# Two-layer image state-space network with selective scans, gating and feed-forward blocks

A Trainium2 kernel in raw Bass, and a series of changes to it. Each change is traced through the code, then its result is given.

The kernel runs as a sequence of phases, each with its own program for SyncE, TensorE, ScalarE, VectorE and GpSimd, and passes activations between phases through DRAM scratch tensors. Most phases cut the 4096 tokens into eight chunks of 512 and handle them in pairs, with two buffer slots `s`. `scan0_phase` loops over three channel groups and a list of scan steps. `scan1_phase` takes the 16 states of each chunk in turn, with single buffers `q_a`, `q_b`, `q_c` and double buffers `bs`, `ub`, `h`, `g`. Semaphores order everything: many start two counts ahead through `lead`, so `done(i)` means step i is complete and `freed(i)` means step i - 2 is complete.

## The inputs

The reference program's inputs, by name, type and shape:

~~~text
x: float32 [4, 48, 64, 64]
L0_conv_in_w: float32 [96, 48]
L0_conv_in_b: float32 [96]
L0_conv_dw_w: float32 [96, 1, 3, 3]
L0_conv_dw_b: float32 [96]
L0_conv_x_proj_weight: float32 [4, 5, 96]
L0_conv_dt_projs_weight: float32 [4, 96, 3]
L0_conv_dt_projs_bias: float32 [4, 96]
L0_conv_A_logs: float32 [384, 1]
L0_conv_Ds: float32 [384]
L0_conv_ln_w: float32 [96]
L0_conv_ln_b: float32 [96]
L0_conv_out_w: float32 [48, 96]
L0_conv_out_b: float32 [48]
L0_ffn_W1: float32 [192, 48]
L0_ffn_b1: float32 [192]
L0_ffn_W2: float32 [48, 192]
L0_ffn_b2: float32 [48]
L1_conv_in_proj_w: float32 [192, 48]
L1_conv_conv2d_w: float32 [96, 1, 3, 3]
L1_conv_m_in_proj_w: float32 [192, 96]
L1_conv_m_conv1d_w: float32 [96, 1, 3]
L1_conv_m_conv1d_b: float32 [96]
L1_conv_m_x_proj_w: float32 [38, 96]
L1_conv_m_dt_proj_w: float32 [96, 6]
L1_conv_m_dt_proj_b: float32 [96]
L1_conv_m_A_log: float32 [96, 16]
L1_conv_m_D: float32 [96]
L1_conv_m_out_proj_w: float32 [96, 96]
L1_conv_out_proj_w: float32 [48, 96]
L1_ffn_W1: float32 [192, 48]
L1_ffn_b1: float32 [192]
L1_ffn_W2: float32 [48, 192]
L1_ffn_b2: float32 [48]
~~~

## The kernel

This version passes the check below. Parts that the changes do not touch are left out, as marked.

~~~python
from contextlib import ExitStack
import concourse.bass as bass
from concourse import mybir
F32 = mybir.dt.float32
BF16 = mybir.dt.bfloat16
F16 = mybir.dt.float16
F8 = mybir.dt.float8e5
ALU = mybir.AluOpType
ACT = mybir.ActivationFunctionType
B, C, H, W = 4, 48, 64, 64
T = H * W
DI = 96
K4 = 4
R0 = 3
NS = 16
R1 = 6
P = 128
J = DI // 32
ROWS = 8
CH = ROWS * W
NCH = T // CH
TC = 1024
NTC = T // TC
EPS5, EPS6 = 0, 1
HID = 4 * C
CIN = 113
LOG_EXP_SET, LOG_SET, SILU_SET = "natural_log_exp_and_others", "natural_log", "silu_and_others"
LEAD = 2
def done(i):
    return i + 1 + LEAD
def freed(i):
    return i + 1
def lead(eng, *sems):
    for sem in sems:
        eng.sem_inc(sem, LEAD)
def bcast(ap, n):
    return ap.unsqueeze(1).broadcast_to([ap.shape[0], n, ap.shape[1]])
class Mem:
    def __init__(self, nc, scope, sems):
        self.nc, self.scope, self.sems = nc, scope, sems
    def sb(self, name, shape, dtype=F32):
        return self.scope.enter_context(self.nc.sbuf_tensor(name, shape, dtype))
    def ps(self, name, shape, dtype=F32):
        return self.scope.enter_context(self.nc.psum_tensor(name, shape, dtype))
    def sem(self, name):
        handle = self.nc.alloc_semaphore(name=name)
        self.sems.append(handle)
        return handle
def weights_phase(nc, D, G, sems):
    with ExitStack() as scope:
# ... lines 51 to 86 left out
        def _(sp):
            for dst, src in loads:
                sp.dma_start(dst, src).then_inc(loaded, 16)
            sp.wait_ge(filled, 2)
            for y in (0, H + 1):
                sp.dma_start(D["xpad"][:, :, y, :].rearrange("b c w -> c b w"),
                             zero[0:C + 1, 0:B * W].rearrange("c (b w) -> c b w", b=B)).then_inc(stored, 16)
            sp.dma_start(D["xpad"][:, C, 1:H + 1, :].rearrange("b r w -> b (r w)"), one[:]).then_inc(stored, 16)
            sp.wait_ge(stored, 48)
            sp.nop(nofuse=True)
        @block.gpsimd
        def _(pool):
            nc.gpsimd.memset(zero[:], 0.0).then_inc(filled, 1)
            nc.gpsimd.memset(one[:], 1.0).then_inc(filled, 1)
        @block.scalar
        def _(act):
            act.preload_act_table_set(LOG_EXP_SET)
            act.wait_ge(loaded, 16 * len(loads))
            nc.scalar.activation(G["a1"][:], alog1[:], ACT.Exp).then_inc(alog_exp, 1)
        @block.tensor
        def _(pe):
            pe.wait_ge(loaded, 16 * len(loads))
            for j in range(J):
                last = nc.tensor.matmul(ps[:], out0[:, j, 0, :], lnb[:, j:j + 1], start=(j == 0), stop=(j == J - 1))
            last.then_inc(bias_mm, 1)
        @block.vector
        def _(dve):
            dve.wait_ge(loaded, 16 * len(loads))
            nc.vector.tensor_tensor(G["conv0"][:], bcast(in0[:], 6), dw0[:], ALU.mult).then_inc(made, 1)
            nc.vector.tensor_tensor(G["conv1"][:], bcast(in1[:], 6), dw1[:], ALU.mult).then_inc(made, 1)
            nc.vector.tensor_tensor(G["m_in_taps"][:], bcast(m_in[:], 3), c1w[:], ALU.mult).then_inc(made, 1)
            for j in range(J):
                nc.vector.tensor_scalar(G["out0"][:, j], out0[:, j], lnw[:, j:j + 1], None, ALU.mult).then_inc(made, 1)
            dve.wait_ge(bias_mm, 1)
            nc.vector.tensor_tensor(G["out0_bias"][:], ps[:], outb[:], ALU.add).then_inc(made, 1)
            for i in range(2):
                nc.vector.tensor_copy(G[f"w1_{i}"][:], wf[i][0][:], saturate=False).then_inc(made, 1)
                nc.vector.tensor_copy(G[f"w2_{i}"][:], wf[i][1][:], saturate=False).then_inc(made, 1)
                nc.vector.tensor_copy(b8[i][0][:], wf[i][2][:], saturate=False).then_inc(cast, 1)
                nc.vector.tensor_copy(b8[i][1][:], wf[i][3][:], saturate=False).then_inc(cast, 1)
            dve.wait_ge(cast, 4)
            for i in range(2):
                nc.vector.tensor_copy(G[f"b1_{i}"][:], b8[i][0][:]).then_inc(made, 1)
                nc.vector.tensor_copy(G[f"b2_{i}"][:], b8[i][1][:]).then_inc(made, 1)
            dve.wait_ge(alog_exp, 1)
            nc.vector.tensor_scalar(G["a1"][:], G["a1"][:], -1.0, None, ALU.mult).then_inc(made, 1)
class Norm:
    def __init__(self, nc, m, G, tag, eps, q, sq, rs):
# ... lines 135 to 144 left out
    def pe_var(self, pe, i, s):
        pe.wait_ge(self.squared, i + 1)
        for p in range(2):
            last = self.nc.tensor.matmul(self.q[s][:, 2 + p, :], self.G["omat"][:], self.sq[s][:, p, :],
                                         start=True, stop=True)
        last.then_inc(self.var, 1)
# ... lines 151 to 219 left out
def tokens(i):
    return bass.ds(i * CH, CH)
# ... lines 222 to 231 left out
def load_dense(sp, tile, src, i, sem):
    sp.dma_start(tile, src[:, :, tokens(i)].rearrange("b d t -> d b t")).then_inc(sem, 16)
# ... lines 234 to 243 left out
def norm_phase(nc, D, G, sems):
    with ExitStack() as scope:
# ... lines 246 to 253 left out
        def _(pool):
            for s in range(2):
                nc.gpsimd.memset(x[s][:], 0.0).then_inc(zeroed, 1)
        @block.sync
        def _(sp):
            sp.wait_ge(zeroed, 2)
            for s in range(2):
                sp.sem_inc(stored[s], 64)
                load_x(sp, x[s], D["x"], s, loaded[s])
            def step(i, s, more):
                if more:
                    sp.wait_ge(norm.centred, i + 1)
                    sp.nop(nofuse=True)
                    load_x(sp, x[s], D["x"], i + 2, loaded[s])
                sp.wait_ge(ready, done(i))
                sp.nop(nofuse=True)
                store_xn(sp, D["xpad"], xn[s], i, stored[s])
            chunk_pairs(sp, step)
            for s in range(2):
                sp.wait_ge(stored[s], (NCH // 2 + 1) * 64)
                sp.nop(nofuse=True)
        @block.tensor
        def _(pe):
            with pe.Fori(0, NCH // 2) as pair:
                i0 = 2 * pair
                for s in range(2):
                    pe.wait_ge(loaded[s], dma_done(i0 + s, s, 64))
                    pe.wait_ge(ready, freed(i0 + s))
                    norm.pe_centre(x[s], s)
                for s in range(2):
                    norm.pe_var(pe, i0 + s, s)
        @block.scalar
        def _(act):
            act.preload_act_table_set(LOG_EXP_SET)
            with act.Fori(0, NCH // 2) as pair:
                i0 = 2 * pair
                for s in range(2):
                    norm.act_square(act, i0 + s, s)
                for s in range(2):
                    norm.act_rstd(act, i0 + s, s)
        @block.vector
        def _(dve):
            lead(dve, ready)
            with dve.Fori(0, NCH // 2) as pair:
                i0 = 2 * pair
                for s in range(2):
                    dve.wait_ge(stored[s], dma_done(i0 + s, s, 64))
                    norm.dve_scale(dve, i0 + s, s, xn[s][:]).then_inc(ready, 1)
# ... lines 302 to 307 left out
def dma_done(i, s, n):
    return (i - s) * (n // 2) + n
# ... lines 310 to 328 left out
def conv0_phase(nc, D, G, sems):
    with ExitStack() as scope:
# ... lines 331 to 343 left out
        def _(pool):
            for s in range(2):
                nc.gpsimd.memset(cv[s][:], 0.0).then_inc(zeroed, 1)
        @block.sync
        def _(sp):
# ... lines 349 to 352 left out
            def step(i, s, more):
# ... lines 354 to 365 left out
                for part in range(3):
                    sp.dma_start(D["bc0"][part, :, tokens(i)], bc[s][64:DI, part, :]).then_inc(stored[s], 16)
            chunk_pairs(sp, step)
            for s in range(2):
# ... lines 370 to 372 left out
        def _(pe):
            lead(pe, conv, proj)
            with pe.Fori(0, NCH // 2) as pair:
                i0 = 2 * pair
                for s in range(2):
                    i = i0 + s
                    pe.wait_ge(loaded[s], dma_done(i, s, 32))
                    pe.wait_ge(left, freed(i))
                    pe.wait_ge(dt_out, freed(i))
                    conv_chunk(nc, q[s], G["conv0"], cv[s]).then_inc(conv, 1)
                for s in range(2):
                    pe.wait_ge(act_z, done(i0 + s))
                    for b in range(B):
                        last = nc.tensor.matmul(q[s][0:DI, 0, :], G["l0_xproj"][:, b, :], z[s][:, b, :],
                                                start=(b == 0), stop=(b == B - 1))
                    last.then_inc(proj, 1)
        @block.scalar
        def _(act):
            act.preload_act_table_set(SILU_SET)
            lead(act, act_z, dt_out, hi, mid)
            with act.Fori(0, NCH // 2) as pair:
                i0 = 2 * pair
                for s in range(2):
                    i = i0 + s
                    act.wait_ge(conv, done(i))
                    act.wait_ge(stored[s], dma_done(i, s, nst))
                    nc.scalar.activation(z[s][:], q[s][0:DI, :, :], ACT.Silu,
                                         bias=G["l0_dwb"][:, 0:1]).then_inc(act_z, 1)
                for s in range(2):
                    i = i0 + s
                    act.wait_ge(proj, done(i))
                    nc.scalar.activation(dt[s][:], q[s][0:B * K4 * R0, 0, :], ACT.Identity).then_inc(dt_out, 1)
                    nc.scalar.activation(bc[s][64:DI, 0, :], q[s][64:DI, 0, :], ACT.Identity).then_inc(hi, 1)
                for s in range(2):
                    act.wait_ge(left, done(i0 + s))
                    nc.scalar.activation(bc[s][64:DI, 1, :], rest[s][64:DI, :], ACT.Identity).then_inc(mid, 1)
        @block.vector
        def _(dve):
            lead(dve, left, lo)
            with dve.Fori(0, NCH // 2) as pair:
                i0 = 2 * pair
                for s in range(2):
                    i = i0 + s
                    dve.wait_ge(hi, done(i))
                    nc.vector.tensor_tensor(rest[s][64:DI, :], q[s][64:DI, 0, :], bc[s][64:DI, 0, :],
                                            ALU.subtract).then_inc(left, 1)
                for s in range(2):
                    dve.wait_ge(mid, done(i0 + s))
                    nc.vector.tensor_tensor(bc[s][64:DI, 2, :], rest[s][64:DI, :], bc[s][64:DI, 1, :],
                                            ALU.subtract).then_inc(lo, 1)
def scan0_phase(nc, D, G, sems):
    with ExitStack() as scope:
# ... lines 425 to 448 left out
        def _(sp):
            sp.wait_ge(filled, 2)
            sp.dma_start(dtx[0][0:48, :], D["dt0"]).then_inc(loaded, 16)
            for part in range(3):
                sp.dma_start(bcx[0][32 * part:32 * part + 32, :], D["bc0"][part]).then_inc(loaded, 16)
            sp.sem_inc(y_stored, 64)
            with sp.Fori(0, J) as j:
                sp.wait_ge(summed, j + LEAD)
                sp.nop(nofuse=True)
                for b in range(B):
                    sp.dma_start(zrow[32 * b:32 * b + 32, :], D["z0"][b, bass.ds(j * 32, 32), :]).then_inc(j_loaded, 16)
                sp.dma_start(wdt[:], D["l0_dt"][bass.ds(j, 1)].rearrange("o r k p -> (o r) k p")).then_inc(j_loaded, 16)
                sp.dma_start(a0[:], D["l0_alog"][bass.ds(j, 1)].rearrange("o p k -> (o p) k")).then_inc(j_loaded, 16)
                sp.dma_start(ds[:], D["l0_Ds"][bass.ds(j, 1)].rearrange("o p k -> (o p) k")).then_inc(j_loaded, 16)
                sp.wait_ge(summed, done(j))
                sp.nop(nofuse=True)
                for b in range(B):
                    sp.dma_start(D["y0"][b, bass.ds(j * 32, 32), :], yrow[32 * b:32 * b + 32, :]).then_inc(y_stored, 16)
            sp.wait_ge(y_stored, 64 * (J + 1))
            sp.nop(nofuse=True)
        @block.tensor
        def _(pe):
            lead(pe, dt_mm, b_mm, c_mm)
            pe.wait_ge(turned, 4)
            with pe.Fori(0, J) as j:
                pe.wait_ge(j_loaded, 112 * j + 112)
                for st, (k, col, back, c, sl) in enumerate(steps):
                    i, s = j * n + st, st % 2
                    pe.wait_ge(delta, freed(i))
                    for v in range(0, TC, CH):
                        last = nc.tensor.matmul(q_dt[s][:, v:v + CH], wdt[:, k, :],
                                                dtx[col][:, sl.start + v:sl.start + v + CH], start=True, stop=True)
                    last.then_inc(dt_mm, 1)
                    pe.wait_ge(driven, freed(i + 1))
                    for v in range(0, TC, CH):
                        last = nc.tensor.matmul(q_b[:, v:v + CH], G["selbc0"][:, k, :],
                                                bcx[col][:, sl.start + v:sl.start + v + CH], start=True, stop=True)
                    last.then_inc(b_mm, 1)
                    pe.wait_ge(read, freed(i + 1))
                    for v in range(0, TC, CH):
                        last = nc.tensor.matmul(q_c[:, v:v + CH], G["selbc0"][:, K4 + k, :],
                                                bcx[col][:, sl.start + v:sl.start + v + CH], start=True, stop=True)
                    last.then_inc(c_mm, 1)
        @block.scalar
        def _(act):
            act.preload_act_table_set(LOG_EXP_SET)
            lead(act, absd, expd, lnd, da_ready)
            with act.Fori(0, J) as j:
                act.wait_ge(j_loaded, 112 * j + 112)
                nc.scalar.activation(a0[:], a0[:], ACT.Exp).then_inc(a_exp, 1)
                act.wait_ge(summed, j + LEAD)
                nc.scalar.activation(zcol[:].rearrange("p (w h) -> p w h", w=W),
                                     zrow[:].rearrange("p (h w) -> p w h", h=H), ACT.Identity).then_inc(z_turned, 1)
                act.wait_ge(d_ready, j + 1)
                act.wait_ge(y_stored, 64 * j + 64)
                nc.scalar.activation(yrow[:], zrow[:], ACT.Identity, scale=dsum[:, 0:1]).then_inc(y_begun, 1)
                act.wait_ge(a_ready, j + 1)
                for st in range(n + 1):
                    if st < n:
                        i, s = j * n + st, st % 2
                        act.wait_ge(dt_mm, done(i))
                        act.wait_ge(delta, freed(i))
                        nc.scalar.activation(sp_l[s][:], q_dt[s][:], ACT.Abs).then_inc(absd, 1)
                        act.wait_ge(absd, done(i))
                        nc.scalar.activation(sp_l[s][:], sp_l[s][:], ACT.Exp, scale=-1.0).then_inc(expd, 1)
                        act.wait_ge(expd, done(i))
                        nc.scalar.activation(sp_l[s][:], sp_l[s][:], ACT.Ln, bias=G["eps"][:, 2:3]).then_inc(lnd, 1)
                    if st > 0:
                        i, s = j * n + st - 1, (st - 1) % 2
                        act.wait_ge(delta, done(i))
                        act.wait_ge(scanned, freed(i))
                        nc.scalar.activation(da[s][:], dl[s][:], ACT.Exp,
                                             scale=a0[:, steps[st - 1][0]:steps[st - 1][0] + 1]).then_inc(da_ready, 1)
        @block.vector
        def _(dve):
            lead(dve, delta, driven, scanned, read, summed)
            with dve.Fori(0, J) as j:
                dve.wait_ge(j_loaded, 112 * j + 112)
                nc.vector.reduce_sum(dsum[:], ds[:], mybir.AxisListType.X).then_inc(d_ready, 1)
                dve.wait_ge(a_exp, j + 1)
                nc.vector.tensor_scalar(a0[:], a0[:], -1.0, None, ALU.mult).then_inc(a_ready, 1)
                for st in range(n + 1):
                    if st < n:
                        i, s = j * n + st, st % 2
                        dve.wait_ge(lnd, done(i))
                        dve.wait_ge(da_ready, freed(i))
                        dve.wait_ge(u_ready, freed(i))
                        nc.vector.scalar_tensor_tensor(dl[s][:], q_dt[s][:], 0.0, sp_l[s][:], ALU.max,
# ... lines 537 to 592 left out
def back0_phase(nc, D, G, sems):
    with ExitStack() as scope:
# ... lines 595 to 607 left out
        def _(pool):
            for s in range(2):
                nc.gpsimd.memset(x[s][:], 0.0).then_inc(zeroed, 1)
# ... lines 611 to 638 left out
        def _(pe):
            lead(pe, mean, var, proj)
            with pe.Fori(0, NCH // 2) as pair:
                i0 = 2 * pair
                for s in range(2):
                    pe.wait_ge(loaded[s], dma_done(i0 + s, s, 128))
                    pe.wait_ge(xn_ready, freed(i0 + s))
                    for j in range(J):
                        last = nc.tensor.matmul(q[s][:, 0, :], G["o96"][:], y[s][:, j, :], start=(j == 0), stop=(j == J - 1))
# ... lines 648 to 667 left out
                for s in range(2):
                    ffn.pe_out(pe, i0 + s, s)
                for s in range(2):
                    pe.wait_ge(ffn.done, i0 + s + 1)
                    norm.pe_centre(x[s], s)
                for s in range(2):
                    norm.pe_var(pe, i0 + s, s)
        @block.scalar
        def _(act):
            act.preload_act_table_set(LOG_EXP_SET)
            lead(act, squared, log, rstd)
            with act.Fori(0, NCH // 2) as pair:
                i0 = 2 * pair
                for s in range(2):
                    act.wait_ge(centred, done(i0 + s))
                    nc.scalar.activation(ysq[s][:], y[s][:], ACT.Square).then_inc(squared, 1)
                for s in range(2):
                    act.wait_ge(var, done(i0 + s))
                    nc.scalar.activation(yrs[s][:], q[s][:, 1, :], ACT.Ln, bias=G["eps"][:, 0:1]).then_inc(log, 1)
                    act.wait_ge(log, done(i0 + s))
                    nc.scalar.activation(yrs[s][:], yrs[s][:], ACT.Exp, scale=-0.5).then_inc(rstd, 1)
                for s in range(2):
                    ffn.norm.act_square(act, i0 + s, s)
# ... lines 691 to 701 left out
        def _(dve):
            lead(dve, centred, normed, x1, xn_ready)
            with dve.Fori(0, NCH // 2) as pair:
                i0 = 2 * pair
                for s in range(2):
                    dve.wait_ge(mean, done(i0 + s))
                    nc.vector.tensor_tensor(y[s][:], y[s][:], bcast(q[s][:, 0, :], J), ALU.subtract).then_inc(centred, 1)
                for s in range(2):
                    dve.wait_ge(rstd, done(i0 + s))
                    nc.vector.tensor_tensor(y[s][:], y[s][:], bcast(yrs[s][:], J), ALU.mult).then_inc(normed, 1)
                for s in range(2):
                    dve.wait_ge(proj, done(i0 + s))
                    nc.vector.scalar_tensor_tensor(x[s][:], q[s][:, 2:4, :], G["out0_bias"][:, 0:1], x[s][:], ALU.add,
                                                   ALU.add).then_inc(x1, 1)
                for s in range(2):
                    ffn.dve_quantise(dve, i0 + s, s)
                for s in range(2):
                    ffn.dve_hidden(dve, i0 + s, s)
                for s in range(2):
                    ffn.dve_out(dve, i0 + s, s, x[s][:])
                for s in range(2):
                    dve.wait_ge(stored_n[s], dma_done(i0 + s, s, 64))
                    norm.dve_scale(dve, i0 + s, s, xn[s][:]).then_inc(xn_ready, 1)
def front1_phase(nc, D, G, sems):
    with ExitStack() as scope:
# ... lines 727 to 737 left out
        def _(pool):
            for s in range(2):
                nc.gpsimd.memset(cv[s][:], 0.0).then_inc(zeroed, 1)
            nc.gpsimd.memset(xa[1][:], 0.0).then_inc(zeroed, 1)
# ... lines 742 to 766 left out
        def _(pe):
            lead(pe, conv, gate_mm, xm_mm, z_mm)
            with pe.Fori(0, NCH // 2) as pair:
                i0 = 2 * pair
                for s in range(2):
                    pe.wait_ge(loaded[s], dma_done(i0 + s, s, 32))
                    pe.wait_ge(z_ready, freed(i0 + s))
                    conv_chunk(nc, q[s], G["conv1"], cv[s]).then_inc(conv, 1)
                for s in range(2):
# ... lines 776 to 787 left out
                    last.then_inc(xm_mm, 1)
                for s in range(2):
                    pe.wait_ge(xm_ready, done(i0 + s))
                    for b in range(B):
                        last = nc.tensor.matmul(q[s][0:DI, b, :], G["l1_min_z"][:], xa[s][:, b, 2:2 + CH],
                                                start=True, stop=True)
                    last.then_inc(z_mm, 1)
        @block.scalar
        def _(act):
            act.preload_act_table_set(SILU_SET)
            lead(act, xa_ready, gate, xm_ready, z_ready)
            with act.Fori(0, NCH // 2) as pair:
                i0 = 2 * pair
                for s in range(2):
                    act.wait_ge(conv, done(i0 + s))
                    act.wait_ge(tail, done(i0 + s) - 1)
                    act.wait_ge(z_mm, freed(i0 + s))
                    nc.scalar.activation(xa[s][:, :, 2:2 + CH], q[s][0:DI, :, :], ACT.Silu).then_inc(xa_ready, 1)
                for s in range(2):
                    act.wait_ge(gate_mm, done(i0 + s))
                    act.wait_ge(stored[s], dma_done(i0 + s, s, 48))
                    nc.scalar.activation(gt[s][:], q[s][0:DI, :, :], ACT.Silu).then_inc(gate, 1)
                for s in range(2):
                    act.wait_ge(xm_mm, done(i0 + s))
                    nc.scalar.activation(xm[s][:], q[s][0:DI, :, :], ACT.Silu,
                                         bias=G["l1_c1b"][:, 0:1]).then_inc(xm_ready, 1)
                for s in range(2):
                    act.wait_ge(z_mm, done(i0 + s))
                    nc.scalar.activation(sz[s][:], q[s][0:DI, :, :], ACT.Silu).then_inc(z_ready, 1)
        @block.vector
        def _(dve):
            dve.wait_ge(zeroed, 3)
            lead(dve, tail)
            with dve.Fori(0, NCH // 2) as pair:
                i0 = 2 * pair
                for s in range(2):
                    dve.wait_ge(xm_mm, freed(i0 + s))
                    dve.wait_ge(xa_ready, done(i0 + s) - 1)
                    nc.vector.tensor_copy(xa[s][:, :, 0:2], xa[1 - s][:, :, CH:CH + 2]).then_inc(tail, 1)
def drive1_phase(nc, D, G, sems):
    with ExitStack() as scope:
# ... lines 829 to 842 left out
        def _(sp):
            for s in range(2):
                sp.sem_inc(stored[s], nst)
                load_pack(sp, xm[s], D["xm1"], s, loaded[s])
            def step(i, s, more):
                sp.wait_ge(lo, done(i))
                sp.nop(nofuse=True)
                for part in range(3):
                    sp.dma_start(D["bc1"][part, :, tokens(i)], bc[s][:, part, :]).then_inc(stored[s], 16)
                sp.wait_ge(delta, done(i))
                sp.nop(nofuse=True)
                store_pack(sp, D["delta1"], dl[s], i, stored[s])
                sp.wait_ge(driven, done(i))
                sp.nop(nofuse=True)
                store_pack(sp, D["du1"], du[s], i, stored[s])
                if more:
                    load_pack(sp, xm[s], D["xm1"], i + 2, loaded[s])
            chunk_pairs(sp, step)
            for s in range(2):
                sp.wait_ge(stored[s], (NCH // 2 + 1) * nst)
                sp.nop(nofuse=True)
        @block.tensor
        def _(pe):
            lead(pe, proj, dt_mm)
            pe.wait_ge(filled, 4)
            with pe.Fori(0, NCH // 2) as pair:
                i0 = 2 * pair
                for s in range(2):
                    pe.wait_ge(loaded[s], dma_done(i0 + s, s, 64))
                    pe.wait_ge(delta, freed(i0 + s))
                    pe.wait_ge(left, freed(i0 + s))
                    for j in range(J):
                        nc.tensor.matmul(q[s][:, 0, :], G["l1_xbc"][:, j, :], xm[s][:, j, :],
                                         start=(j == 0), stop=(j == J - 1))
                    for j in range(J):
                        last = nc.tensor.matmul(q[s][0:B * R1, 1, :], G["l1_xdt"][:, j, :], xm[s][:, j, :],
                                                start=(j == 0), stop=(j == J - 1))
                    last.then_inc(proj, 1)
                for s in range(2):
                    pe.wait_ge(dr_ready, done(i0 + s))
                    for j in range(J):
                        last = nc.tensor.matmul(q[s][:, 1 + j, :], G["l1_dtw"][:, j, :], dr[s][:], start=True, stop=True)
                    last.then_inc(dt_mm, 1)
        @block.scalar
        def _(act):
            lead(act, hi, dr_ready, mid, absd, expd, one_e, lnd)
            with act.Fori(0, NCH // 2) as pair:
                i0 = 2 * pair
                for s in range(2):
                    i = i0 + s
                    act.wait_ge(proj, done(i))
                    act.wait_ge(stored[s], dma_done(i, s, nst))
                    nc.scalar.activation(bc[s][:, 0, :], q[s][:, 0, :], ACT.Identity).then_inc(hi, 1)
                    nc.scalar.activation(dr[s][0:B * R1, :], q[s][0:B * R1, 1, :], ACT.Identity).then_inc(dr_ready, 1)
                for s in range(2):
                    i = i0 + s
                    act.wait_ge(left, done(i))
                    nc.scalar.activation(bc[s][:, 1, :], rest[s][:], ACT.Identity).then_inc(mid, 1)
                    act.wait_ge(dt_mm, done(i))
                    act.wait_ge(delta, freed(i))
                    nc.scalar.activation(ab[s][:], q[s][:, 1:4, :], ACT.Abs).then_inc(absd, 1)
                for s in range(2):
                    i = i0 + s
                    act.wait_ge(absd, done(i))
                    nc.scalar.activation(e[s][:], ab[s][:], ACT.Exp, scale=-1.0).then_inc(expd, 1)
                    act.wait_ge(expd, done(i))
                    nc.scalar.activation(w[s][:], e[s][:], ACT.Identity, bias=G["eps"][:, 2:3]).then_inc(one_e, 1)
                act.preload_act_table_set(LOG_SET)
                for s in range(2):
                    i = i0 + s
                    act.wait_ge(one_e, done(i))
                    nc.scalar.activation(ab[s][:], w[s][:], ACT.Ln).then_inc(lnd, 1)
        @block.gpsimd
        def _(pool):
            for s in range(2):
                nc.gpsimd.memset(dr[s][:], 0.0).then_inc(filled, 1)
            pool.wait_ge(filled, 2)
            for s in range(2):
                nc.gpsimd.memset(dr[s][32:33, :], 1.0).then_inc(filled, 1)
            lead(pool, fixed, driven)
            with pool.Fori(0, NCH // 2) as pair:
                i0 = 2 * pair
                for s in range(2):
                    pool.wait_ge(lost, done(i0 + s))
                    nc.gpsimd.tensor_tensor(ab[s][:], ab[s][:], w[s][:], ALU.subtract).then_inc(fixed, 1)
                for s in range(2):
                    pool.wait_ge(delta, done(i0 + s))
                    nc.gpsimd.tensor_tensor(du[s][:], dl[s][:], xm[s][:], ALU.mult).then_inc(driven, 1)
        @block.vector
        def _(dve):
            lead(dve, left, lo, lost, delta)
            with dve.Fori(0, NCH // 2) as pair:
                i0 = 2 * pair
                for s in range(2):
                    dve.wait_ge(hi, done(i0 + s))
                    nc.vector.tensor_tensor(rest[s][:], q[s][:, 0, :], bc[s][:, 0, :], ALU.subtract).then_inc(left, 1)
                for s in range(2):
                    dve.wait_ge(mid, done(i0 + s))
                    nc.vector.tensor_tensor(bc[s][:, 2, :], rest[s][:], bc[s][:, 1, :], ALU.subtract).then_inc(lo, 1)
                for s in range(2):
                    dve.wait_ge(lnd, done(i0 + s))
                    nc.vector.scalar_tensor_tensor(w[s][:], w[s][:], -1.0, e[s][:], ALU.add,
                                                   ALU.subtract).then_inc(lost, 1)
                for s in range(2):
                    dve.wait_ge(fixed, done(i0 + s))
                    dve.wait_ge(driven, freed(i0 + s))
                    nc.vector.scalar_tensor_tensor(dl[s][:], q[s][:, 1:4, :], 0.0, ab[s][:], ALU.max,
                                                   ALU.add).then_inc(delta, 1)
def scan1_phase(nc, D, G, sems):
    with ExitStack() as scope:
# ... lines 953 to 968 left out
        def _(sp):
            def load(i, s):
                for part in range(3):
                    sp.dma_start(bc[s][32 * part:32 * part + 32, :, :],
                                 D["bc1"][part, :, tokens(i)].rearrange("(g r) t -> r g t", g=4)).then_inc(loaded[s], 16)
                for tile, name in ((dl, "delta1"), (du, "du1"), (xm, "xm1"), (sz, "sz1")):
                    load_pack(sp, tile[s], D[name], i, loaded[s])
            for s in range(2):
                sp.sem_inc(stored[s], 64)
                load(s, s)
            def step(i, s, more):
                sp.wait_ge(y_ready, done(i))
                sp.nop(nofuse=True)
                if more:
                    load(i + 2, s)
                store_pack(sp, D["ym1"], y[s], i, stored[s])
            chunk_pairs(sp, step)
            for s in range(2):
                sp.wait_ge(stored[s], (NCH // 2 + 1) * 64)
                sp.nop(nofuse=True)
        @block.tensor
        def _(pe):
            lead(pe, b_mm, c_mm, added)
            def add_up(k, n, r):
                pe.wait_ge(read, done(k))
                for j in range(J):
                    last = nc.tensor.matmul(q_y[:, j, :], G["ident"][:], g[r][:, j, :], start=(n == 0), stop=(n == NS - 1))
                last.then_inc(added, 1)
            with pe.Fori(0, NCH // 2) as pair:
                i0 = 2 * pair
                for s in range(2):
                    i = i0 + s
                    pe.wait_ge(loaded[s], dma_done(i, s, nld))
                    for n in range(NS):
                        k, r = i * NS + n, n % 2
                        pe.wait_ge(b_out, done(k) - 1)
                        nc.tensor.matmul(q_b[:], G["seln"][:, n % 8, :], bc[s][:, n // 8, :],
                                         start=True, stop=True).then_inc(b_mm, 1)
                        pe.wait_ge(read, done(k) - 1)
                        nc.tensor.matmul(q_c[:], G["seln"][:, n % 8, :], bc[s][:, 2 + n // 8, :],
                                         start=True, stop=True).then_inc(c_mm, 1)
                        if n == 0:
                            pe.wait_ge(y_d, done(i) - 1)
                        else:
                            add_up(k - 1, n - 1, 1 - r)
                    add_up(i * NS + NS - 1, NS - 1, (NS - 1) % 2)
        @block.scalar
        def _(act):
            act.preload_act_table_set(LOG_EXP_SET)
            lead(act, b_out, da)
            with act.Fori(0, NCH // 2) as pair:
                i0 = 2 * pair
                for s in range(2):
                    i = i0 + s
                    act.wait_ge(loaded[s], dma_done(i, s, nld))
                    for n in range(NS):
                        k, r = i * NS + n, n % 2
                        act.wait_ge(b_mm, done(k))
                        act.wait_ge(ub_ready, freed(k))
                        nc.scalar.activation(bs[r][:], q_b[:], ACT.Identity).then_inc(b_out, 1)
                        for j in range(J):
                            act.wait_ge(scanned, 3 * k + j + LEAD)
                            nc.scalar.activation(q_a[:, j, :], dl[s][:, j, :], ACT.Exp,
                                                 scale=G["a1"][:, j, n:n + 1]).then_inc(da, 1)
        @block.gpsimd
        def _(pool):
            nc.gpsimd.memset(state[:], 0.0).then_inc(cleared, 1)
            lead(pool, ub_ready)
            with pool.Fori(0, NCH // 2) as pair:
                i0 = 2 * pair
                for s in range(2):
                    i = i0 + s
                    pool.wait_ge(loaded[s], dma_done(i, s, nld))
                    for n in range(NS):
                        k, r = i * NS + n, n % 2
                        pool.wait_ge(b_out, done(k))
                        pool.wait_ge(kept, freed(k))
                        nc.gpsimd.tensor_tensor(ub[r][:], du[s][:], bcast(bs[r][:], J), ALU.mult).then_inc(ub_ready, 1)
        @block.vector
        def _(dve):
            dve.wait_ge(cleared, 1)
            lead(dve, kept, read, y_ready)
            dve.sem_inc(scanned, LEAD)
            dve.sem_inc(y_d, LEAD)
            with dve.Fori(0, NCH // 2) as pair:
                i0 = 2 * pair
                for s in range(2):
                    i = i0 + s
                    for n in range(NS):
                        k, r = i * NS + n, n % 2
                        dve.wait_ge(ub_ready, done(k))
                        dve.wait_ge(kept, done(k) - 1)
                        for j in range(J):
                            dve.wait_ge(da, 3 * k + j + 1 + LEAD)
                            nc.vector.tensor_tensor_scan(h[r][:, j, :], q_a[:, j, :], ub[r][:, j, :],
                                                         state[:, n, j:j + 1], ALU.mult, ALU.add).then_inc(scanned, 1)
                        dve.wait_ge(scanned, 3 * k + 3 + LEAD)
                        nc.vector.tensor_copy(state[:, n, :], h[r][:, :, CH - 1]).then_inc(kept, 1)
                        dve.wait_ge(c_mm, done(k))
                        dve.wait_ge(added, freed(k))
                        nc.vector.tensor_tensor(g[r][:], h[r][:], bcast(q_c[:], J), ALU.mult).then_inc(read, 1)
                    dve.wait_ge(added, done(i * NS + NS - 1))
                    dve.wait_ge(stored[s], dma_done(i, s, 64))
                    for j in range(J):
                        last = nc.vector.scalar_tensor_tensor(y[s][:, j, :], xm[s][:, j, :], G["l1_D"][:, j:j + 1],
                                                              q_y[:, j, :], ALU.mult, ALU.add)
                    last.then_inc(y_d, 1)
                    dve.wait_ge(y_d, done(i))
                    nc.vector.tensor_tensor(y[s][:], y[s][:], sz[s][:], ALU.mult).then_inc(y_ready, 1)
def back1_phase(nc, D, G, sems):
    with ExitStack() as scope:
# ... lines 1080 to 1088 left out
        def _(pool):
            for s in range(2):
                nc.gpsimd.memset(x[s][:], 0.0).then_inc(zeroed, 1)
        @block.sync
        def _(sp):
            def load(i, s):
                load_x(sp, x[s], D["x2"], i, loaded[s])
                load_dense(sp, y[s][:], D["ym1"], i, loaded[s])
                load_dense(sp, gt[s][:], D["gate1"], i, loaded[s])
            sp.wait_ge(zeroed, 2)
            for s in range(2):
                load(s, s)
            def step(i, s, more):
                sp.wait_ge(ffn.done, i + 1)
                sp.nop(nofuse=True)
                store_x(sp, D["out"], x[s], i, stored[s])
                if more:
                    sp.wait_ge(stored[s], dma_done(i, s, 64))
                    sp.nop(nofuse=True)
                    load(i + 2, s)
            chunk_pairs(sp, step)
            for s in range(2):
                sp.wait_ge(stored[s], (NCH // 2) * 64)
                sp.nop(nofuse=True)
# ... lines 1113 to 1131 left out
                    ffn.norm.pe_centre(x[s], s)
                for s in range(2):
                    ffn.norm.pe_var(pe, i0 + s, s)
                for s in range(2):
                    ffn.pe_hidden(pe, i0 + s, s)
                for s in range(2):
                    ffn.pe_out(pe, i0 + s, s)
        @block.scalar
        def _(act):
            act.preload_act_table_set(LOG_EXP_SET)
            with act.Fori(0, NCH // 2) as pair:
                i0 = 2 * pair
                for s in range(2):
                    ffn.norm.act_square(act, i0 + s, s)
                for s in range(2):
                    ffn.norm.act_rstd(act, i0 + s, s)
                for s in range(2):
                    ffn.act_hidden(act, i0 + s, s)
                for s in range(2):
                    ffn.act_out(act, i0 + s, s)
        @block.vector
        def _(dve):
            lead(dve, gated, x3)
            with dve.Fori(0, NCH // 2) as pair:
                i0 = 2 * pair
                for s in range(2):
                    dve.wait_ge(inner, done(i0 + s))
                    nc.vector.tensor_tensor(y[s][:], q[s][0:DI, :, :], gt[s][:], ALU.mult).then_inc(gated, 1)
                for s in range(2):
                    dve.wait_ge(proj, done(i0 + s))
                    nc.vector.tensor_tensor(x[s][:], q[s][:, 0:2, :], x[s][:], ALU.add).then_inc(x3, 1)
                for s in range(2):
                    ffn.dve_quantise(dve, i0 + s, s)
                for s in range(2):
                    ffn.dve_hidden(dve, i0 + s, s)
                for s in range(2):
                    ffn.dve_out(dve, i0 + s, s, x[s][:])
KEPT = [("cmat", [P, P], F32), ("omat", [P, P], F32), ("o96", [P, P], F32), ("ident", [P, P], F32),
# ... lines 1170 to 1177 left out
SCRATCH = [("xpad", [B, C + 1, H + 2, W], F32), ("z0", [B, DI, T], F32), ("dt0", [B * K4 * R0, T], F32),
# ... lines 1179 to 1181 left out
def build(nc, D):
    for name, shape, dtype in SCRATCH:
        D[name] = nc.dram_tensor(f"scratch_{name}", shape, dtype, kind="Internal").ap()
    with ExitStack() as whole:
        G = {name: whole.enter_context(nc.sbuf_tensor(f"k_{name}", shape, dtype)) for name, shape, dtype in KEPT}
        for phase in (weights_phase, norm_phase, conv0_phase, scan0_phase, back0_phase, front1_phase, drive1_phase,
# ... lines 1188 to 1192 left out
                def _(pool):
                    for sem in sems:
                        pool.sem_clear(sem)
            for sem in sems:
                nc.release_semaphore(sem)
def kernel(**inputs):
# ... lines 1199 to 1216 left out
    put["eps"] = np.tile(np.array([[1e-5, 1e-6, 1.0]], f32), (P, 1))
# ... lines 1218 to 1260 left out
    def per_channel(v):
        v = np.moveaxis(v.reshape(v.shape[:-1] + (J, 32)), (-2, -1), (0, 1))
        return np.tile(v, (1, B) + (1,) * (v.ndim - 2))
# ... lines 1264 to 1293 left out
    put["l1_c1w"] = np.tile(a["L1_conv_m_conv1d_w"].reshape(DI, 3).T[None], (DI, 1, 1))
# ... lines 1295 to 1317 left out
    for name, v in put.items():
        v = np.ascontiguousarray(v)
        arrays[f"in_{name}"] = v
        D[name] = nc.dram_tensor(f"in_{name}", list(v.shape), mybir.dt.from_np(v.dtype), kind="ExternalInput").ap()
    D["out"] = nc.dram_tensor("out_x", [B, C, T], F32, kind="ExternalOutput").ap()
# ... lines 1323 to 1326 left out
~~~

## The check

Each version is built for the chip and then run in the instruction-level simulator with its race detector on. The run must end, and the outputs must be finite and agree with the reference within bounds. A version can fail by a data race (a PSUM bank conflict among them), a semaphore race, a deadlock, NaN or inf, wrong values, a read of memory that it has not written, or a refusal by the build. The simulator fills memory that was never written with NaN and refuses most reads of bytes that still belong to an earlier tile.

## Change 1, to the kernel above

This one passes the check and is taken as given; a later change starts from it.

~~~diff
--- before.py
+++ after.py
@@ -24,7 +24,7 @@
 EPS5, EPS6 = 0, 1
 HID = 4 * C
 CIN = 113
-LOG_EXP_SET, LOG_SET, SILU_SET = "natural_log_exp_and_others", "natural_log", "silu_and_others"
+LOG_EXP_SET, SILU_SET = "natural_log_exp_and_others", "silu_and_others"
 LEAD = 2
 def done(i):
     return i + 1 + LEAD
@@ -794,7 +794,6 @@
                     last.then_inc(z_mm, 1)
         @block.scalar
         def _(act):
-            act.preload_act_table_set(SILU_SET)
             lead(act, xa_ready, gate, xm_ready, z_ready)
             with act.Fori(0, NCH // 2) as pair:
                 i0 = 2 * pair
@@ -901,15 +900,10 @@
                     act.wait_ge(dt_mm, done(i))
                     act.wait_ge(delta, freed(i))
                     nc.scalar.activation(ab[s][:], q[s][:, 1:4, :], ACT.Abs).then_inc(absd, 1)
-                for s in range(2):
-                    i = i0 + s
                     act.wait_ge(absd, done(i))
                     nc.scalar.activation(e[s][:], ab[s][:], ACT.Exp, scale=-1.0).then_inc(expd, 1)
                     act.wait_ge(expd, done(i))
                     nc.scalar.activation(w[s][:], e[s][:], ACT.Identity, bias=G["eps"][:, 2:3]).then_inc(one_e, 1)
-                act.preload_act_table_set(LOG_SET)
-                for s in range(2):
-                    i = i0 + s
                     act.wait_ge(one_e, done(i))
                     nc.scalar.activation(ab[s][:], w[s][:], ACT.Ln).then_inc(lnd, 1)
         @block.gpsimd
~~~

## Change 2, on top of change 1

~~~diff
--- before.py
+++ after.py
@@ -24,7 +24,7 @@
 EPS5, EPS6 = 0, 1
 HID = 4 * C
 CIN = 113
-LOG_EXP_SET, SILU_SET = "natural_log_exp_and_others", "silu_and_others"
+LOG_EXP_SET, LOG_SET, SILU_SET = "natural_log_exp_and_others", "natural_log", "silu_and_others"
 LEAD = 2
 def done(i):
     return i + 1 + LEAD
@@ -100,7 +100,6 @@
             nc.gpsimd.memset(one[:], 1.0).then_inc(filled, 1)
         @block.scalar
         def _(act):
-            act.preload_act_table_set(LOG_EXP_SET)
             act.wait_ge(loaded, 16 * len(loads))
             nc.scalar.activation(G["a1"][:], alog1[:], ACT.Exp).then_inc(alog_exp, 1)
         @block.tensor
@@ -284,7 +283,6 @@
                     norm.pe_var(pe, i0 + s, s)
         @block.scalar
         def _(act):
-            act.preload_act_table_set(LOG_EXP_SET)
             with act.Fori(0, NCH // 2) as pair:
                 i0 = 2 * pair
                 for s in range(2):
@@ -472,13 +470,19 @@
             pe.wait_ge(turned, 4)
             with pe.Fori(0, J) as j:
                 pe.wait_ge(j_loaded, 112 * j + 112)
-                for st, (k, col, back, c, sl) in enumerate(steps):
-                    i, s = j * n + st, st % 2
-                    pe.wait_ge(delta, freed(i))
-                    for v in range(0, TC, CH):
-                        last = nc.tensor.matmul(q_dt[s][:, v:v + CH], wdt[:, k, :],
-                                                dtx[col][:, sl.start + v:sl.start + v + CH], start=True, stop=True)
-                    last.then_inc(dt_mm, 1)
+                for st in range(n + 1):
+                    if st < n:
+                        i, s = j * n + st, st % 2
+                        k, col, back, c, sl = steps[st]
+                        pe.wait_ge(delta, freed(i))
+                        for v in range(0, TC, CH):
+                            last = nc.tensor.matmul(q_dt[s][:, v:v + CH], wdt[:, k, :],
+                                                    dtx[col][:, sl.start + v:sl.start + v + CH], start=True, stop=True)
+                        last.then_inc(dt_mm, 1)
+                    if st == 0:
+                        continue
+                    i = j * n + st - 1
+                    k, col, back, c, sl = steps[st - 1]
                     pe.wait_ge(driven, freed(i + 1))
                     for v in range(0, TC, CH):
                         last = nc.tensor.matmul(q_b[:, v:v + CH], G["selbc0"][:, k, :],
@@ -674,7 +678,6 @@
                     norm.pe_var(pe, i0 + s, s)
         @block.scalar
         def _(act):
-            act.preload_act_table_set(LOG_EXP_SET)
             lead(act, squared, log, rstd)
             with act.Fori(0, NCH // 2) as pair:
                 i0 = 2 * pair
@@ -1008,22 +1011,24 @@
                     add_up(i * NS + NS - 1, NS - 1, (NS - 1) % 2)
         @block.scalar
         def _(act):
-            act.preload_act_table_set(LOG_EXP_SET)
             lead(act, b_out, da)
             with act.Fori(0, NCH // 2) as pair:
                 i0 = 2 * pair
                 for s in range(2):
                     i = i0 + s
                     act.wait_ge(loaded[s], dma_done(i, s, nld))
-                    for n in range(NS):
-                        k, r = i * NS + n, n % 2
-                        act.wait_ge(b_mm, done(k))
-                        act.wait_ge(ub_ready, freed(k))
-                        nc.scalar.activation(bs[r][:], q_b[:], ACT.Identity).then_inc(b_out, 1)
-                        for j in range(J):
-                            act.wait_ge(scanned, 3 * k + j + LEAD)
-                            nc.scalar.activation(q_a[:, j, :], dl[s][:, j, :], ACT.Exp,
-                                                 scale=G["a1"][:, j, n:n + 1]).then_inc(da, 1)
+                    for n in range(NS + 1):
+                        if n < NS:
+                            k, r = i * NS + n, n % 2
+                            act.wait_ge(b_mm, done(k))
+                            act.wait_ge(ub_ready, freed(k))
+                            nc.scalar.activation(bs[r][:], q_b[:], ACT.Identity).then_inc(b_out, 1)
+                        if n > 0:
+                            k = i * NS + n - 1
+                            for j in range(J):
+                                act.wait_ge(scanned, 3 * k + j + 1)
+                                nc.scalar.activation(q_a[:, j, :], dl[s][:, j, :], ACT.Exp,
+                                                     scale=G["a1"][:, j, n - 1:n]).then_inc(da, 1)
         @block.gpsimd
         def _(pool):
             nc.gpsimd.memset(state[:], 0.0).then_inc(cleared, 1)
@@ -1042,7 +1047,7 @@
         def _(dve):
             dve.wait_ge(cleared, 1)
             lead(dve, kept, read, y_ready)
-            dve.sem_inc(scanned, LEAD)
+            dve.sem_inc(scanned, J)
             dve.sem_inc(y_d, LEAD)
             with dve.Fori(0, NCH // 2) as pair:
                 i0 = 2 * pair
@@ -1132,7 +1137,6 @@
                     ffn.pe_out(pe, i0 + s, s)
         @block.scalar
         def _(act):
-            act.preload_act_table_set(LOG_EXP_SET)
             with act.Fori(0, NCH // 2) as pair:
                 i0 = 2 * pair
                 for s in range(2):
~~~

The change drops several table preloads, restores `LOG_SET`, delays `scan0_phase`'s `q_b` and `q_c` matmuls and `scan1_phase`'s `q_a` activations by one step, and starts `scanned` at `J`. Two things are to be checked: whether `scan0_phase`'s reordered matmuls and their waits on `delta`, `driven` and `read` can always advance, and whether VectorE's wait on `scanned` before copying `h[r]` into `state` covers all of that step's scans.

In `scan0_phase` TensorE now issues `q_dt` of step i before `q_b` and `q_c` of step i - 1. `pe.wait_ge(delta, freed(i))` asks for i + 1 with 2 given in advance, so for deltas through step i - 2. By then `q_dt` through i - 1 and `q_b`, `q_c` through i - 2 are issued, and the `lnd` that this delta awaits needs no `dt_mm` after its own. `driven` and `read` keep `freed(i + 1)` for the same step. These waits advance.

In `scan1_phase`, `dve.sem_inc(scanned, J)` gives 3, and each scan adds 1. The copy into `state` still waits by `dve.wait_ge(scanned, 3 * k + 3 + LEAD)`. At k = 0 that is 5: 3 in advance plus two scans. The third scan writes `h[0][:, 2, :]`, and the copy reads column `CH - 1` of all three rows.

No other wait stands between them. The Trainium skill's VectorE page says the pipeline drain after an op does not make a same-engine read-after-write safe, and reports a freshly written tail read stale. The copy races with the third scan.

Verdict: it fails with a data race.

Result: the version failed with a data race.

~~~text
RaceCondition: Single-core race (core 0)
READ(s_h0) without proper synchronization with prior op WRITE(s_h0) which is DVE instruction #368, but this READ is only synchronized with DVE instructions through #367.
Prior Instruction I-4628 : DVE TensorScalarPtr wait:S[s_da]>=R[DVE_tmp_4625] out=[dt.float32@s_h0_set+1024:[[1536, 128], [1, 512]]] in=[dt.float32@s_qa_set+1024:[[1536, 128], [1, 512]], dt.float32@s_state_set+2:[[48, 128], [1, 1]], dt.float32@s_ub0_set+1024:[[1536, 128], [1, 512]]] op0=AluOpType.mult reverse0=False op1=AluOpType.add reverse1=False apply_transpose=False is_tensor_scalar_addr=False is_scalar_tensor_tensor=True is_tensor_tensor_scan=True negate_second_output=False  update:S[s_scanned]++1
[cut]
~~~

## Change 3, to the kernel above

~~~diff
--- before.py
+++ after.py
@@ -388,7 +388,6 @@
                     last.then_inc(proj, 1)
         @block.scalar
         def _(act):
-            act.preload_act_table_set(SILU_SET)
             lead(act, act_z, dt_out, hi, mid)
             with act.Fori(0, NCH // 2) as pair:
                 i0 = 2 * pair
@@ -999,19 +998,20 @@
                 for s in range(2):
                     i = i0 + s
                     pe.wait_ge(loaded[s], dma_done(i, s, nld))
-                    for n in range(NS):
-                        k, r = i * NS + n, n % 2
-                        pe.wait_ge(b_out, done(k) - 1)
-                        nc.tensor.matmul(q_b[:], G["seln"][:, n % 8, :], bc[s][:, n // 8, :],
-                                         start=True, stop=True).then_inc(b_mm, 1)
-                        pe.wait_ge(read, done(k) - 1)
-                        nc.tensor.matmul(q_c[:], G["seln"][:, n % 8, :], bc[s][:, 2 + n // 8, :],
-                                         start=True, stop=True).then_inc(c_mm, 1)
-                        if n == 0:
-                            pe.wait_ge(y_d, done(i) - 1)
-                        else:
-                            add_up(k - 1, n - 1, 1 - r)
-                    add_up(i * NS + NS - 1, NS - 1, (NS - 1) % 2)
+                    for n in range(NS + 2):
+                        k = i * NS + n
+                        if n < NS:
+                            pe.wait_ge(b_out, done(k) - 1)
+                            nc.tensor.matmul(q_b[:], G["seln"][:, n % 8, :], bc[s][:, n // 8, :],
+                                             start=True, stop=True).then_inc(b_mm, 1)
+                        if 1 <= n <= NS:
+                            pe.wait_ge(read, done(k - 1) - 1)
+                            nc.tensor.matmul(q_c[:], G["seln"][:, (n - 1) % 8, :], bc[s][:, 2 + (n - 1) // 8, :],
+                                             start=True, stop=True).then_inc(c_mm, 1)
+                        if n >= 2:
+                            if n == 2:
+                                pe.wait_ge(y_d, done(i) - 1)
+                            add_up(k - 2, n - 2, n % 2)
         @block.scalar
         def _(act):
             act.preload_act_table_set(LOG_EXP_SET)
@@ -1021,15 +1021,18 @@
                 for s in range(2):
                     i = i0 + s
                     act.wait_ge(loaded[s], dma_done(i, s, nld))
-                    for n in range(NS):
-                        k, r = i * NS + n, n % 2
-                        act.wait_ge(b_mm, done(k))
-                        act.wait_ge(ub_ready, freed(k))
-                        nc.scalar.activation(bs[r][:], q_b[:], ACT.Identity).then_inc(b_out, 1)
-                        for j in range(J):
-                            act.wait_ge(scanned, 3 * k + j + LEAD)
-                            nc.scalar.activation(q_a[:, j, :], dl[s][:, j, :], ACT.Exp,
-                                                 scale=G["a1"][:, j, n:n + 1]).then_inc(da, 1)
+                    for n in range(NS + 1):
+                        if n < NS:
+                            k, r = i * NS + n, n % 2
+                            act.wait_ge(b_mm, done(k))
+                            act.wait_ge(ub_ready, freed(k))
+                            nc.scalar.activation(bs[r][:], q_b[:], ACT.Identity).then_inc(b_out, 1)
+                        if n > 0:
+                            k = i * NS + n - 1
+                            for j in range(J):
+                                act.wait_ge(scanned, 3 * k + j + 1)
+                                nc.scalar.activation(q_a[:, j, :], dl[s][:, j, :], ACT.Exp,
+                                                     scale=G["a1"][:, j, n - 1:n]).then_inc(da, 1)
         @block.gpsimd
         def _(pool):
             nc.gpsimd.memset(state[:], 0.0).then_inc(cleared, 1)
@@ -1048,25 +1051,29 @@
         def _(dve):
             dve.wait_ge(cleared, 1)
             lead(dve, kept, read, y_ready)
-            dve.sem_inc(scanned, LEAD)
+            dve.sem_inc(scanned, J)
             dve.sem_inc(y_d, LEAD)
             with dve.Fori(0, NCH // 2) as pair:
                 i0 = 2 * pair
                 for s in range(2):
                     i = i0 + s
-                    for n in range(NS):
-                        k, r = i * NS + n, n % 2
-                        dve.wait_ge(ub_ready, done(k))
-                        dve.wait_ge(kept, done(k) - 1)
-                        for j in range(J):
-                            dve.wait_ge(da, 3 * k + j + 1 + LEAD)
-                            nc.vector.tensor_tensor_scan(h[r][:, j, :], q_a[:, j, :], ub[r][:, j, :],
-                                                         state[:, n, j:j + 1], ALU.mult, ALU.add).then_inc(scanned, 1)
-                        dve.wait_ge(scanned, 3 * k + 3 + LEAD)
-                        nc.vector.tensor_copy(state[:, n, :], h[r][:, :, CH - 1]).then_inc(kept, 1)
-                        dve.wait_ge(c_mm, done(k))
-                        dve.wait_ge(added, freed(k))
-                        nc.vector.tensor_tensor(g[r][:], h[r][:], bcast(q_c[:], J), ALU.mult).then_inc(read, 1)
+                    for n in range(NS + 1):
+                        if n < NS:
+                            k, r = i * NS + n, n % 2
+                            dve.wait_ge(ub_ready, done(k))
+                            dve.wait_ge(read, freed(k))
+                            for j in range(J):
+                                dve.wait_ge(da, 3 * k + j + 1 + LEAD)
+                                nc.vector.tensor_tensor_scan(h[r][:, j, :], q_a[:, j, :], ub[r][:, j, :],
+                                                             state[:, n, j:j + 1], ALU.mult, ALU.add).then_inc(scanned, 1)
+                        if n > 0:
+                            k, r = i * NS + n - 1, (n - 1) % 2
+                            dve.wait_ge(scanned, 3 * k + 3 + J)
+                            nc.vector.tensor_copy(state[:, n - 1, :], h[r][:, :, CH - 1]).then_inc(kept, 1)
+                            dve.wait_ge(c_mm, done(k))
+                            dve.wait_ge(added, freed(k))
+                            nc.vector.tensor_tensor(g[r][:], h[r][:], bcast(q_c[:], J), ALU.mult).then_inc(read, 1)
+                    dve.wait_ge(kept, done(i * NS + NS - 1))
                     dve.wait_ge(added, done(i * NS + NS - 1))
                     dve.wait_ge(stored[s], dma_done(i, s, 64))
                     for j in range(J):
~~~

The change removes `conv0_phase`'s `SILU_SET` preload and staggers `scan1_phase`'s loops on TensorE, ScalarE and VectorE across neighbouring steps, with new waits and `scanned` starting at `J`. Two things are to be checked: whether the staggered waits on `b_out`, `ub_ready`, `scanned`, `read` and `added` form no cycle, and whether scans overwrite `h[r]` only after the copy into `state` and the product into `g[r]` have read it.

The scans of step k need `ub_ready` and `da` of step k and, by `dve.wait_ge(read, freed(k))`, k - 1 products beyond the 2 in advance: steps through k - 2. Up to n = 14 ScalarE issues that `da` behind the `bs` copy of step k + 1, whose `q_b` follows `read` of k - 2 and `b_out` of k. `ub` of step k needs `kept` through k - 2. VectorE issues the copy and product of k - 2 one trip before these scans, and that product needs `q_c` of k - 2 and `added` through k - 4. Traced back, each chain from VectorE's trip k ends at its trip k - 1 or earlier, so no circle closes.

`h[r]` was last read in step k - 2. `pool.wait_ge(kept, freed(k))` puts that copy before `ub`, and the `read` wait covers the product. The copy waits for `3 * k + 3 + J`: 3 in advance plus all 3(k + 1) scans. The `kept` wait after the loop completes `state` before the next chunk.

For `conv0_phase`, the Trainium skill's ScalarE page says a compiler pass puts a table load before every activation that needs one, so Silu keeps its set.

Verdict: it passes the check.

Result: the version passed the check.

## Change 4, on top of change 3

~~~diff
--- before.py
+++ after.py
@@ -388,6 +388,7 @@
                     last.then_inc(proj, 1)
         @block.scalar
         def _(act):
+            act.preload_act_table_set(SILU_SET)
             lead(act, act_z, dt_out, hi, mid)
             with act.Fori(0, NCH // 2) as pair:
                 i0 = 2 * pair
@@ -471,13 +472,19 @@
             pe.wait_ge(turned, 4)
             with pe.Fori(0, J) as j:
                 pe.wait_ge(j_loaded, 112 * j + 112)
-                for st, (k, col, back, c, sl) in enumerate(steps):
-                    i, s = j * n + st, st % 2
-                    pe.wait_ge(delta, freed(i))
-                    for v in range(0, TC, CH):
-                        last = nc.tensor.matmul(q_dt[s][:, v:v + CH], wdt[:, k, :],
-                                                dtx[col][:, sl.start + v:sl.start + v + CH], start=True, stop=True)
-                    last.then_inc(dt_mm, 1)
+                for st in range(n + 1):
+                    if st < n:
+                        i, s = j * n + st, st % 2
+                        k, col, back, c, sl = steps[st]
+                        pe.wait_ge(delta, freed(i))
+                        for v in range(0, TC, CH):
+                            last = nc.tensor.matmul(q_dt[s][:, v:v + CH], wdt[:, k, :],
+                                                    dtx[col][:, sl.start + v:sl.start + v + CH], start=True, stop=True)
+                        last.then_inc(dt_mm, 1)
+                    if st == 0:
+                        continue
+                    i = j * n + st - 1
+                    k, col, back, c, sl = steps[st - 1]
                     pe.wait_ge(driven, freed(i + 1))
                     for v in range(0, TC, CH):
                         last = nc.tensor.matmul(q_b[:, v:v + CH], G["selbc0"][:, k, :],
@@ -1030,7 +1037,7 @@
                         if n > 0:
                             k = i * NS + n - 1
                             for j in range(J):
-                                act.wait_ge(scanned, 3 * k + j + 1)
+                                act.wait_ge(scanned, 3 * k - 2 + j + LEAD)
                                 nc.scalar.activation(q_a[:, j, :], dl[s][:, j, :], ACT.Exp,
                                                      scale=G["a1"][:, j, n - 1:n]).then_inc(da, 1)
         @block.gpsimd
@@ -1051,7 +1058,7 @@
         def _(dve):
             dve.wait_ge(cleared, 1)
             lead(dve, kept, read, y_ready)
-            dve.sem_inc(scanned, J)
+            dve.sem_inc(scanned, LEAD)
             dve.sem_inc(y_d, LEAD)
             with dve.Fori(0, NCH // 2) as pair:
                 i0 = 2 * pair
@@ -1061,14 +1068,13 @@
                         if n < NS:
                             k, r = i * NS + n, n % 2
                             dve.wait_ge(ub_ready, done(k))
-                            dve.wait_ge(read, freed(k))
                             for j in range(J):
                                 dve.wait_ge(da, 3 * k + j + 1 + LEAD)
                                 nc.vector.tensor_tensor_scan(h[r][:, j, :], q_a[:, j, :], ub[r][:, j, :],
                                                              state[:, n, j:j + 1], ALU.mult, ALU.add).then_inc(scanned, 1)
                         if n > 0:
                             k, r = i * NS + n - 1, (n - 1) % 2
-                            dve.wait_ge(scanned, 3 * k + 3 + J)
+                            dve.wait_ge(scanned, 3 * k + 3 + LEAD)
                             nc.vector.tensor_copy(state[:, n - 1, :], h[r][:, :, CH - 1]).then_inc(kept, 1)
                             dve.wait_ge(c_mm, done(k))
                             dve.wait_ge(added, freed(k))
~~~

The change restores `conv0_phase`'s `SILU_SET` preload, delays `scan0_phase`'s `q_b` and `q_c` matmuls by one step, starts `scanned` at `LEAD` with adjusted waits, and drops the `read` wait before `scan1_phase`'s scans. Two things are to be checked: whether every scan into `h[r]` is ordered after the `g[r]` product that reads its old contents, and whether `scan0_phase`'s reordered TensorE waits can always advance.

Scans of step k write `h[r]`, last read by the product of step k - 2, which VectorE issues just in front of them. Only `ub_ready` and `da` are awaited now. Through n = 14 `da` carries the order: it follows the `bs` copy of step k + 1, whose `q_b` TensorE issues after awaiting k - 1 products.

At n = 15 no further `bs` copy exists. `q_b` of step 15 follows trip 14's `pe.wait_ge(read, done(k - 1) - 1)`, which is 15: 13 products, steps 0 to 12. `ub_ready` rests on 16 counts of `kept`, 14 copies, and the copy of step 13 stands before its product. The first `q_a` row awaits `scanned` at 45, so 43 scans, all issued before that product. No semaphore orders the product of step 13 reading `h[1]` before the scan of step 15 writing it; queue position is only issue order.

In `scan0_phase`, `q_dt` of step i awaits delta i - 2 after `q_b` and `q_c` through i - 2 are issued, so those waits advance. The race on `h[1]` remains.

Verdict: it fails with a data race.

Result: the version failed with a data race.

~~~text
RaceCondition: Single-core race (core 0)
WRITE(s_h1) without proper synchronization with prior op READ(s_h1) which is DVE instruction #438, but this WRITE is only synchronized with DVE instructions through #437.
Prior Instruction I-4879 : DVE TensorTensor wait:S[s_added]>=R[DVE_tmp_4792] out=[dt.float32@s_g1_set:[[1536, 128], [1, 1536]]] in=[dt.float32@s_h1_set:[[1536, 128], [1, 1536]], dt.float32@s_qc_set:[[512, 128], [0, 3], [1, 512]]] op=AluOpType.mult  update:S[s_read]++1
[cut]
~~~
